# A change to a kernel

A Trainium2 kernel in raw Bass. Each change is traced through the code before it is run; then its result is given, and at the end why.

## The inputs

From the reference program:

~~~python
kernel_name = 'mk_gnn_resnorm_d1_gnn_r8_97a9ef'
~~~

The reference program's inputs, by name, type and shape:

~~~text
x: float32 [6250, 128]
src: int32 [206250]
dst: int32 [206250]
edge_type_6: int32 [206250]
node_type_3: int32 [6250]
L0_gnn_Wk: float32 [2, 3, 128, 128]
L0_gnn_Wq: float32 [2, 3, 128, 128]
L0_gnn_Wv: float32 [2, 3, 128, 128]
L0_gnn_Wa: float32 [2, 3, 128, 128]
L0_gnn_pri: float32 [2, 8, 6]
L0_gnn_Watt: float32 [2, 8, 6, 16, 16]
L0_gnn_Wmsg: float32 [2, 8, 6, 16, 16]
L0_gnn_skip: float32 [2, 3]
~~~

## The kernel

This version passes the check below. Parts that the changes do not touch are left out, as marked.

~~~python
from contextlib import ExitStack
import concourse.bass as bass
from concourse import mybir
ALU = mybir.AluOpType
ACT = mybir.ActivationFunctionType
F32 = mybir.dt.float32
BF16 = mybir.dt.bfloat16
I32 = mybir.dt.int32
X_AXIS = mybir.AxisListType.X
P = 128
N, D, H = 6250, 128, 8
HD = D // H
NT, ET, L = 3, 6, 2
E = 206250
EPS = 1e-5
BIG = 2.0 ** 100
TE = P
CT = P // H
QT = 4
NQ = CT // QT
NCH = -(-E // (TE * CT))
TILES = NCH * CT
NG = -(-TILES // P)
FULL = E // TE
REST = E - FULL * TE
GL = TILES - (NG - 1) * P
NPAD = 6400
NB = 256
NBLK = NPAD // NB
XT = -(-N // P)
XR = N - (XT - 1) * P
ROW = 2 * D
M_A, M_C, M_D, M_AM, M_CM, M_DM, M_W = 0, 129, 257, 385, 513, 641, 770
R_A, R_C, R_CR, R_AR, R_W = 0, 16, 32, 48, 128
STEPS = [
    "run_max_fwd", "run_max", "max_edges", "max_carry", "max_left", "max_right_in", "max_right_top",
    "max_right", "max_carry_on", "max_pick", "max_picked", "max_first", "max_all", "shifted",
    "alpha_arg", "run_sum_fwd", "run_sum", "sum_edges", "sum_carry_in", "sum_carry", "sum_left",
    "sum_right_in", "sum_right_top", "sum_right", "sum_pick", "sum_picked", "sum_first", "sum_all",
    "sum_inverse", "weights", "acc_factor",
]
K_DVE = len(STEPS)
PE_STEPS = ["max_rows", "max_cols", "sum_rows", "sum_cols", "weights_e", "factor_cols"]
K_PE = len(PE_STEPS)
# ... lines 45 to 78 stand in the diff
    with ExitStack() as kept:
        def sb(name, shape, dt=F32, ctx=kept):
            return ctx.enter_context(nc.sbuf_tensor(name, shape, dt))
        def sem(name):
            return kept.enter_context(nc.semaphore(name))
        banks = [kept.enter_context(nc.psum_tensor(f"bank{i}", [P, 512], F32)) for i in range(8)]
# ... lines 85 to 91 stand in the diff
        tile_sel = sb("tile_sel", [P, CT])
        head_sel = sb("head_sel", [P, H])
        head_rep = sb("head_rep", [H, P])
# ... lines 95 to 101 stand in the diff
            "w_in", "bd_zero", "bd_scaled", "masked", "tables_kv", "kvq_done", "kv_sb", "q_sb", "tables_mm", "evac_act",
            "evac_dve", "query_out", "acc_zero")}
        node_sems["table_out"] = [sem(f"table_out_{i}") for i in range(2)]
        edge_sems = edge_semaphores(sem)
        out_sems = {n: sem(n) for n in (
            "wa_in", "neg_exp", "gates", "wa_scaled", "h_masked", "mixed", "x_new", "x_rows", "rows_t",
# ... lines 108 to 117 stand in the diff
        src_i = sb("src_i", [P, NG, TE], I32, ctx)
        et_i = sb("et_i", [P, NG, TE], I32, ctx)
        dst_f = sb("dst_f", [P, NG, TE], F32, ctx)
        row_f = sb("row_f", [P, NG, TE], F32, ctx)
# ... lines 122 to 127 stand in the diff
        last_i = sb("last_i", [NCH, CT + 1], I32, ctx)
        goes_on = sb("goes_on", [NCH, CT], F32, ctx)
        whole = sb("whole", [NCH, CT], F32, ctx)
        rowm = sb("rowm", [NCH, R_W], F32, ctx)
        filled = sem("filled")
        edges_in = sem("edges_in")
        x_loaded = sem("x_loaded")
        ntype_in = sem("ntype_in")
        dst_padded = sem("dst_padded")
        ends_in = sem("ends_in")
        windows_in = sem("windows_in")
        ident_step = sem("ident_step")
        consts = sem("consts")
        prep = sem("prep")
        turned = sem("turned")
        put = sem("put")
        rows_made = sem("rows_made")
        masks_out = sem("masks_out")
        sels = sem("sels")
        places_made = sem("places_made")
        def tiles_view(a, g0, g1):
            return a[g0 * P * TE:g1 * P * TE].rearrange("(g p e) -> p g e", p=P, e=TE)
        with nc.Block() as block:
            @block.sync
            def _(sp):
                sp.dma_start(x_in[:, 0:XT - 1, :], x[0:(XT - 1) * P, :].rearrange("(b p) f -> p b f", p=P)).then_inc(x_loaded, 16)
                sp.dma_start(x_in[0:XR, XT - 1, :], x[(XT - 1) * P:N, :]).then_inc(x_loaded, 16)
                sp.wait_ge(filled, 4)
                g = (NG - 1) * P
                for tile, a in ((dst_i, dst), (src_i, src), (et_i, etype)):
                    sp.dma_start(tile[:, 0:NG - 1, :], tiles_view(a, 0, NG - 1)).then_inc(edges_in, 16)
                    sp.dma_start(tile[0:FULL - g, NG - 1, :], a[g * TE:FULL * TE].rearrange("(p e) -> p e", e=TE)).then_inc(edges_in, 16)
                    sp.dma_start(tile[FULL - g:FULL - g + 1, NG - 1, 0:REST], a[FULL * TE:E].rearrange("(p e) -> p e", p=1)).then_inc(edges_in, 16)
                sp.dma_start(ntype_i[:, :], ntype.rearrange("(a n) -> a n", a=1).to_broadcast([P, N])).then_inc(ntype_in, 16)
                sp.wait_ge(edges_in, 16 * 9)
                sp.dma_start(dst_pad[0:g, :].rearrange("(g p) e -> p g e", p=P), dst_i[:, 0:NG - 1, :]).then_inc(dst_padded, 16)
                sp.dma_start(dst_pad[g:TILES, :], dst_i[0:GL, NG - 1, :]).then_inc(dst_padded, 16)
                sp.wait_ge(dst_padded, 32)
                with nc.allow_non_contiguous_dma(reason="one node of each tile, once"):
                    by_chunk = dst_pad.rearrange("(c t) e -> c t e", t=CT)
                    sp.dma_start(first_i[:, :], by_chunk[:, :, 0]).then_inc(ends_in, 16)
                    sp.dma_start(last_i[:, 1:CT + 1], by_chunk[:, :, TE - 1]).then_inc(ends_in, 16)
                    sp.dma_start(last_i[1:NCH, 0:1], by_chunk[0:NCH - 1, CT - 1:CT, TE - 1]).then_inc(ends_in, 16)
                    sp.dma_start(windows[0:1, :], dst_pad[:, 0:1].rearrange("t a -> a t")).then_inc(windows_in, 16)
                sp.wait_ge(prep, 15)
                sp.dma_start(edge_masks[0:g, :].rearrange("(g p) m -> p g m", p=P), masks[:, 0:NG - 1, :]).then_inc(masks_out, 16)
                sp.dma_start(edge_masks[g:TILES, :], masks[0:GL, NG - 1, :]).then_inc(masks_out, 16)
                sp.wait_ge(places_made, 1)
                sp.dma_start(places[0:g, :].rearrange("(g p) m -> p g m", p=P), rel_h[:, 0:NG - 1, :]).then_inc(masks_out, 16)
# ... lines 177 to 183 stand in the diff
                pool.memset(dst_i[:, :, :], N).then_inc(filled, 1)
                pool.memset(src_i[:, :, :], 0).then_inc(filled, 1)
                pool.memset(et_i[:, :, :], 0).then_inc(filled, 1)
                pool.memset(last_i[:, :], -1).then_inc(filled, 1)
                pool.memset(ident[:, :], 0.0).then_inc(ident_step, 1)
                pool.memset(head_rep[:, :], 0.0).then_inc(ident_step, 1)
                pool.memset(head_exp[:, :], 0.0).then_inc(ident_step, 1)
                pool.memset(head_sum[:, :], 0.0).then_inc(ident_step, 1)
                pool.wait_ge(ident_step, 4)
                mid = head_sum[:, P - H:P]
                pool.memset(mid, 1.0).then_inc(ident_step, 1)
                pool.affine_select(out=ident[:, :], in_=ident[:, :], compare_op=ALU.not_equal, fill=1.0,
                                   base=0, pattern=[[-1, P]], channel_multiplier=1).then_inc(consts, 1)
                v = head_rep[:, :].rearrange("p (t h) -> p t h", h=H)
                pool.affine_select(out=v, in_=v, compare_op=ALU.not_equal, fill=1.0, base=0,
                                   pattern=[[0, CT], [-1, H]], channel_multiplier=1).then_inc(consts, 1)
                v = head_exp[:, :].rearrange("p (h d) -> p h d", h=H)
                pool.affine_select(out=v, in_=v, compare_op=ALU.not_equal, fill=1.0, base=0,
                                   pattern=[[-1, H], [0, HD]], channel_multiplier=1).then_inc(consts, 1)
                pool.wait_ge(ident_step, 5)
                pool.affine_select(out=mid, in_=mid, compare_op=ALU.is_ge, fill=0.0, base=0,
                                   pattern=[[-HD, H]], channel_multiplier=1).then_inc(ident_step, 1)
# ... lines 206 to 215 left out
            def _(dve):
# ... lines 217 to 224 left out
                first = dst_f[:, :, 0:1].to_broadcast([P, NG, TE])
                last = dst_f[:, :, TE - 1:TE].to_broadcast([P, NG, TE])
# ... lines 227 to 254 left out
            def _(pe):
                pe.wait_ge(consts, 1)
                pe.wait_ge(x_loaded, 32)
                for g in range(NT_GROUPS):
                    if g >= 2:
                        pe.wait_ge(put, g - 1)
                    for k, b in enumerate(range(g * 4, min(g * 4 + 4, XT))):
                        n = P if b < XT - 1 else XR
                        last = nc.tensor.transpose(banks[g % 2][:, k * P:k * P + n], x_in[0:n, b, :], ident[0:n, 0:n])
# ... lines 264 to 272 left out
            def _(act):
# ... lines 274 to 285 left out
NT_GROUPS = -(-XT // 4)
def tables(nc, l, s, banks, x_t, acc, ntype_b, Wk, Wq, Wv, pri, Watt, Wmsg, table, queries):
    HALF = ET // 2 * D
    with ExitStack() as ctx:
        def sb(name, shape, dt=F32):
            return ctx.enter_context(nc.sbuf_tensor(f"tab_{name}_{l}", shape, dt))
# ... lines 292 to 302 left out
        with nc.Block() as block:
            @block.sync
            def _(sp):
# ... lines 306 to 327 left out
            def _(pool):
# ... lines 329 to 331 left out
            def _(dve):
# ... lines 333 to 360 left out
            def _(pe):
                t_ = nc.tensor
                pe.wait_ge(s["w_in"], 16 * loads * (l + 1))
                pe.wait_ge(s["bd_scaled"], l + 1)
                def block_of(b, reuse):
# ... lines 366 to 369 left out
                    for i, w in enumerate((wk, wv)):
                        for t in range(NT):
                            last = t_.matmul(kv_ps[:, i * NB:(i + 1) * NB], w[:, t, :], masked[:, t, :], start=(t == 0), stop=(t == NT - 1))
                    last.then_inc(s["tables_kv"], 1)
                    for i in range(2):
                        for t in range(NT):
                            last = t_.matmul(q_ps[:, i * D:(i + 1) * D], masked[:, t, i * P:(i + 1) * P], wq[:, t, :], start=(t == 0), stop=(t == NT - 1))
# ... lines 377 to 391 left out
            def _(act):
                a = nc.scalar
                def block_of(b, reuse):
# ... lines 395 to 399 left out
                    if reuse:
                        act.wait_ge(s["query_out"], (blocks(b) * 16))
                    a.activation(q_rows[:, :, :], q_ps[:, 0:2 * D].rearrange("p (i f) -> p i f", i=2), ACT.Copy).then_inc(s["q_sb"], 1)
                    for i in range(2):
                        for hf in range(2):
                            act.wait_ge(s["tables_mm"], blocks(b) * 8 + (i * 4 + hf + 1))
                            if hf == 0 and reuse:
                                act.wait_ge(s["table_out"][i], (blocks(b) * 16))
                            a.activation(rows[:, i, 3 * hf:3 * hf + 3, 0, :], tab_ps[hf][:, 0:HALF].rearrange("p (t f) -> p t f", f=D), ACT.Copy).then_inc(s["evac_act"], 1)
                block_of(0, l > 0)
                with act.Fori(1, NBLK) as b:
                    block_of(b, True)
def edge_semaphores(sem):
    one = ["onehot_dist", "onehot", "spread_dist", "spread_made", "q_spread", "q_spread_sb", "keys_t", "products",
           "scores", "messages",
           "summed", "added", "stat_steps", "pe_steps", "act_steps", "carry_init"]
# ... lines 416 to 425 stand in the diff
            return ctx.enter_context(nc.sbuf_tensor(f"edge_{name}_{l}", shape, dt))
        ix = [sb(f"ix{p}", [P, 2 * CT], I32) for p in range(2)]
# ... lines 428 to 434 stand in the diff
        spread = [sb(f"spread{i}", [P, QT, TE]) for i in range(2)]
        dist_s = [sb(f"dist_s{i}", [P, QT * TE], BF16) for i in range(2)]
        qe = [sb(f"qe{i}", [P, QT * TE]) for i in range(2)]
        prod = [sb(f"prod{i}", [P, QT * TE]) for i in range(2)]
        msg = sb("msg", [P, CT, D])
        wave = {n: sb(n, [P, TE]) for n in ("max_f", "max_b", "max_1", "max_2", "shift", "ea", "sum_f", "sum_b", "sum_1", "sum_2", "inv", "wts")}
        wts_e = sb("wts_e", [P, P])
# ... lines 442 to 444 left out
        state = [sb(f"state{i}", [H, CT + 1]) for i in range(2)]
        right = [sb(f"right{i}", [H, CT]) for i in range(2)]
        sides = [sb(f"sides{i}", [H, 2, CT]) for i in range(2)]
        alpha_arg = sb("alpha_arg", [H, 1])
        alpha = sb("alpha", [H, 1])
        factor = sb("factor", [H, 1])
        kt_ps, qe_ps, ag_ps, chunk_ps = banks[0:2], banks[2:4], banks[4:6], banks[6:8]
        def scores_t(ch):
            return chunk_ps[ch.par][:, 0:P]
        def wts_ps(ch):
            return chunk_ps[ch.par][:, P:2 * P]
        def rows_ps(ch, i):
            return chunk_ps[ch.par][0:H, 2 * P + 32 * i:2 * P + 32 * i + 2 * CT]
        def cols_ps(ch, i):
            return chunk_ps[ch.par][:, 2 * P + 64 + 32 * i:2 * P + 64 + 32 * i + 2 * CT]
        def factor_ps(ch):
            return chunk_ps[ch.par][:, 3 * P:3 * P + 1]
        K_ADD = CT + 1
        def stat(ch, name):
            return ch.all * K_DVE + (STEPS.index(name) + 1)
        def pe_stat(ch, name):
# ... lines 466 to 475 stand in the diff
                regs = [sp.alloc_register(f"sp_window_{l}_{k}") for k in range(QT)]
# ... lines 477 to 487 stand in the diff
                    if was:
                        sp.wait_ge(s["spread_made"], was.quarters(NQ - 1))
                    sp.dma_start(pl[p][:, :], places[bass.ds(ch.c * CT, CT), :].rearrange("(a t) e -> a (t e)", a=1).to_broadcast([P, CT * TE])).then_inc(s["places_in"][p], 16)
                    sp.dma_start(tm[p][:, :], tile_masks[bass.ds(ch.c, 1), :].to_broadcast([H, R_W])).then_inc(s["masks_in"][p], 16)
                    for q in range(NQ):
                        if was:
                            sp.wait_ge(s["q_spread"], was.quarters(q))
                        sp.load(regs, windows[0:1, bass.ds(ch.c * CT + q * QT, QT)])
                        for k in range(QT):
                            w = sp.snap(regs[k], min_val=0, max_val=N)
                            sp.dma_start(qw[p][:, q * QT + k, :], queries[bass.ds(w, TE), :]).then_inc(s["queries_in"][p][q], 16)
                over_chunks(sp, l, body)
            @block.gpsimd
            def _(pool):
# ... lines 502 to 508 stand in the diff
                        if was:
# ... lines 510 to 517 stand in the diff
                a = nc.scalar
# ... lines 519 to 525 stand in the diff
                    wait(act, s["onehot"], ch.quarters(q) - 2)
                    for k in range(QT):
                        j = q * QT + k
                        last = a.activation(dist[q % 2][:, k, :], ramp[:, :], ACT.Abs, bias=rel[:, j:j + 1], scale=-1.0)
                    last.then_inc(s["onehot_dist"], 1)
                    act.wait_ge(s["onehot_dist"], ch.quarters(q))
                    a.activation(onehot[ch.par][:, q * QT:(q + 1) * QT, :], dist[q % 2][:, :, :], ACT.Relu, bias=1.0, scale=-1.0).then_inc(s["onehot"], 1)
                def build_spread(ch, q, first):
                    if q == 0:
                        act.wait_ge(s["places_in"][ch.par], (ch.use + 1) * 16)
                    wait(act, s["spread_made"], ch.quarters(q) - 2)
                    a.activation(dist_s[q % 2][:, :], pl[ch.par][:, q * QT * TE:(q + 1) * QT * TE], ACT.Abs, bias=lane[:, 0:1]).then_inc(s["spread_dist"], 1)
                    act.wait_ge(s["spread_dist"], ch.quarters(q))
                    if not first:
                        act.wait_ge(s["q_spread"], ch.quarters(q) - 2)
                    a.activation(spread[q % 2][:, :, :].rearrange("p k e -> p (k e)"), dist_s[q % 2][:, :], ACT.Relu, bias=1.0, scale=-1.0).then_inc(s["spread_made"], 1)
                def query_out(ch, q, first):
                    act.wait_ge(s["q_spread"], ch.quarters(q))
                    if not first:
# ... lines 545 to 561 stand in the diff
                        a.activation(wave["ea"][:, :], wave["shift"][:, :], ACT.Exp).then_inc(s["act_steps"], 1)
# ... lines 563 to 580 stand in the diff
                t_ = nc.tensor
                def spread_queries(ch, q, first):
                    pe.wait_ge(s["spread_made"], ch.quarters(q))
                    pe.wait_ge(s["queries_in"][ch.par][q], (ch.use + 1) * (16 * QT))
                    if not first:
                        pe.wait_ge(s["q_spread_sb"], ch.quarters(q) - 2)
                    for k in range(QT):
# ... lines 588 to 598 stand in the diff
                    for k in range(QT):
                        j = q * QT + k
                        last = t_.matmul(scores_t(ch), head_sum[:, P - H - H * j:2 * P - H - H * j], prod[q % 2][:, k * TE:(k + 1) * TE],
                                         start=(j == 0), stop=(j == CT - 1))
                    last.then_inc(s["scores"], 1)
                def sum_messages(ch, q, first):
                    pe.wait_ge(s["messages"], ch.quarters(q))
                    pe.wait_ge(s["onehot"], ch.quarters(q))
                    if not first:
                        done = (ch.all * K_ADD + (1 + (q - 1) * QT)) if q >= 2 else ((ch.all - 1) * K_ADD + (1 + (q + NQ - 1) * QT))
                        pe.wait_ge(s["added"], done)
                    for k in range(QT):
                        last = t_.matmul(ag_ps[q % 2][:, k * TE:(k + 1) * TE], msg[:, q * QT + k, :], onehot[ch.par][:, q * QT + k, :], start=True, stop=True)
                    last.then_inc(s["summed"], 1)
                def to_rows(ch, i, step):
                    pe.wait_ge(s["stat_steps"], stat(ch, step))
                    t_.matmul(rows_ps(ch, i), head_sel[:, :], ends[i][:, :, :].rearrange("p a t -> p (a t)"), start=True, stop=True).then_inc(s["pe_steps"], 1)
                def to_cols(ch, i, step):
# ... lines 617 to 664 stand in the diff
                    dve.wait_ge(s["keys_t"], ch.quarters(q))
                    dve.wait_ge(s["q_spread_sb"], ch.quarters(q))
                    wait(dve, s["scores"], ch.quarters(q) - 2)
                    v.tensor_tensor(prod[q % 2][:, :], kt_ps[q % 2][:, :], qe[q % 2][:, :], ALU.mult).then_inc(s["products"], 1)
                def message(ch, q):
                    w = wts_e[:, q * QT * H:(q + 1) * QT * H].rearrange("p (k h) -> p k h", h=H).unsqueeze(3).to_broadcast([P, QT, H, HD])
# ... lines 671 to 691 stand in the diff
                    m, t = em[ch.par], tm[ch.par]
                    W = wave
                    f = R_W // 2
                    def own(name):
                        next(more, None)
                        dve.wait_ge(s["stat_steps"], stat(ch, name))
                    def rev(ap, n=TE, o=0):
                        return ap[:, o + n - 1:(o - 1 if o else None):-1]
                    fwd_a = m[:, M_A:M_A + TE]
                    dve.wait_ge(s["carry_init"], ch.all + 2 * (l + 1))
                    dve.wait_ge(s["masks_in"][ch.par], (ch.use + 1) * 32)
                    dve.wait_ge(s["scores"], ch.quarters(NQ - 1))
                    v.tensor_tensor_scan(W["max_f"][:, :], fwd_a, scores_t(ch), -BIG, ALU.add, ALU.max).then_inc(s["stat_steps"], 1)
                    own("run_max_fwd")
                    v.tensor_tensor_scan(rev(W["max_b"]), rev(m, TE, M_A + 1), rev(W["max_f"]), -BIG, ALU.add, ALU.max).then_inc(s["stat_steps"], 1)
                    own("run_max")
                    v.tensor_tensor(ends[0][:, :, :], W["max_b"][:, 0:TE:TE - 1].unsqueeze(2).to_broadcast([P, 2, CT]),
                                    tile_sel[:, :].unsqueeze(1).to_broadcast([P, 2, CT]), ALU.mult).then_inc(s["stat_steps"], 1)
                    yield
                    dve.wait_ge(s["pe_steps"], pe_stat(ch, "max_rows"))
                    v.tensor_tensor_scan(state[0][:, 1:CT + 1], t[:, R_A:R_A + CT], rows_ps(ch, 0)[:, CT:2 * CT], state[0][:, 0:1], ALU.add, ALU.max).then_inc(s["stat_steps"], 1)
                    own("max_carry")
                    v.tensor_tensor(sides[0][:, 0, :], state[0][:, 0:CT], t[:, R_C:R_C + CT], ALU.add).then_inc(s["stat_steps"], 1)
                    v.tensor_tensor(right[0][:, :], t[:, R_CR:R_CR + CT], rows_ps(ch, 0)[:, 1:CT + 1], ALU.add).then_inc(s["stat_steps"], 1)
                    own("max_right_in")
                    v.tensor_tensor(right[0][:, :], right[0][:, :], state[0][:, 1:CT + 1], ALU.max).then_inc(s["stat_steps"], 1)
                    own("max_right_top")
                    v.tensor_tensor_scan(rev(sides[0][:, 1, :], CT), rev(t, CT, R_AR), rev(right[0], CT), -BIG, ALU.add, ALU.max).then_inc(s["stat_steps"], 1)
                    v.tensor_copy(state[0][:, 0:1], state[0][:, CT:CT + 1]).then_inc(s["stat_steps"], 1)
                    yield
                    dve.wait_ge(s["pe_steps"], pe_stat(ch, "max_cols"))
                    v.tensor_tensor(picked[0][:, :, :], cols_ps(ch, 0).rearrange("p (a t) -> p a t", a=2), tile_sel[:, :].unsqueeze(1).to_broadcast([P, 2, CT]), ALU.mult).then_inc(s["stat_steps"], 1)
                    own("max_pick")
                    v.tensor_reduce(cols[0][:, :], picked[0][:, :, :], X_AXIS, ALU.add).then_inc(s["stat_steps"], 1)
# ... lines 726 to 739 left out
                                    tile_sel[:, :].unsqueeze(1).to_broadcast([P, 2, CT]), ALU.mult).then_inc(s["stat_steps"], 1)
                    v.tensor_tensor(state[1][:, 0:1], state[1][:, 0:1], alpha[:, :], ALU.mult).then_inc(s["stat_steps"], 1)
# ... lines 742 to 744 left out
                    v.tensor_tensor_scan(state[1][:, 1:CT + 1], t[:, f + R_A:f + R_A + CT], rows_ps(ch, 1)[:, CT:2 * CT], state[1][:, 0:1], ALU.mult, ALU.add).then_inc(s["stat_steps"], 1)
                    own("sum_carry")
                    v.tensor_tensor(sides[1][:, 0, :], state[1][:, 0:CT], t[:, f + R_C:f + R_C + CT], ALU.mult).then_inc(s["stat_steps"], 1)
                    v.tensor_tensor(right[1][:, :], t[:, f + R_CR:f + R_CR + CT], rows_ps(ch, 1)[:, 1:CT + 1], ALU.mult).then_inc(s["stat_steps"], 1)
                    own("sum_right_in")
                    v.tensor_tensor(right[1][:, :], right[1][:, :], state[1][:, 1:CT + 1], ALU.add).then_inc(s["stat_steps"], 1)
                    own("sum_right_top")
                    v.tensor_tensor_scan(rev(sides[1][:, 1, :], CT), rev(t, CT, f + R_AR), rev(right[1], CT), 0.0, ALU.mult, ALU.max).then_inc(s["stat_steps"], 1)
                    yield
                    dve.wait_ge(s["pe_steps"], pe_stat(ch, "sum_cols"))
                    v.tensor_tensor(picked[1][:, :, :], cols_ps(ch, 1).rearrange("p (a t) -> p a t", a=2), tile_sel[:, :].unsqueeze(1).to_broadcast([P, 2, CT]), ALU.mult).then_inc(s["stat_steps"], 1)
                    own("sum_pick")
                    v.tensor_reduce(cols[1][:, :], picked[1][:, :, :], X_AXIS, ALU.add).then_inc(s["stat_steps"], 1)
                    own("sum_picked")
                    v.scalar_tensor_tensor(W["sum_1"][:, :], m[:, M_CM:M_CM + TE], cols[1][:, 0:1], W["sum_b"][:, :], ALU.mult, ALU.add).then_inc(s["stat_steps"], 1)
                    own("sum_first")
                    v.scalar_tensor_tensor(W["sum_2"][:, :], m[:, M_DM:M_DM + TE], cols[1][:, 1:2], W["sum_1"][:, :], ALU.mult, ALU.max).then_inc(s["stat_steps"], 1)
                    own("sum_all")
                    v.reciprocal(W["inv"][:, :], W["sum_2"][:, :]).then_inc(s["stat_steps"], 1)
                    own("sum_inverse")
                    v.tensor_tensor(W["wts"][:, :], W["ea"][:, :], W["inv"][:, :], ALU.mult).then_inc(s["stat_steps"], 1)
                    v.tensor_tensor(factor[:, :], state[1][:, 0:1], W["inv"][0:H, 0:1], ALU.mult).then_inc(s["stat_steps"], 1)
                    own("acc_factor")
# ... lines 768 to 796 stand in the diff
                over_chunks(dve, l, body)
def node_out(nc, l, s, banks, x_t, acc, ntype_b, ident, Wa, skip, x, out):
    last_layer = l == L - 1
    with ExitStack() as ctx:
        def sb(name, shape, dt=F32):
            return ctx.enter_context(nc.sbuf_tensor(f"out_{name}_{l}", shape, dt))
        wa = sb("wa", [P, NT, D])
# ... lines 804 to 807 left out
        w_h = sb("w_h", [P, NT, D])
        w_x = sb("w_x", [P, NT, D])
        masked = [sb(f"masked{i}", [P, 2 * NT, NB]) for i in range(2)]
        fresh = sb("fresh", [P, NB])
        rows = sb("x_rows", [P, D])
        resid = sb("resid", [P, D])
# ... lines 814 to 821 left out
        with nc.Block() as block:
            @block.sync
            def _(sp):
# ... lines 825 to 840 left out
            def _(dve):
# ... lines 842 to 894 left out
            def _(act):
# ... lines 896 to 918 left out
            def _(pe):
                t_ = nc.tensor
                pe.wait_ge(s["wa_scaled"], 2 * NT * (l + 1))
                def block_of(b, i, full=True):
# ... lines 923 to 925 left out
                    for k in range(2 * NT):
                        w = w_h[:, k, :] if k < NT else w_x[:, k - NT, :]
                        last = t_.matmul(mix_ps[i][:, 0:NB], w, masked[i][:, k, :], start=(k == 0), stop=(k == 2 * NT - 1))
# ... lines 929 to 959 left out
~~~

## The check

Each version is built for the chip and then run in the instruction-level simulator with its race detector on. The run must end, and the outputs must be finite and agree with the reference within bounds. A version can fail by a data race, a semaphore race, a deadlock, NaN or inf, wrong values, a read of memory that it has not written, or a refusal by the build. The simulator fills memory that was never written with NaN and refuses most reads of bytes that still belong to an earlier tile. The race detector takes semaphore waits and drains, with what follows from them, as order. Queue order serves between TensorE's matmuls and transposes, except in the row-tile case below; on another engine it does not order a compute instruction's write after an earlier compute instruction's read, whatever the distance. It also counts as data races, when nothing orders them, two engines on one PSUM bank and 32-partition quadrant, reads included; two matmuls from different row tiles of one tiling mode into one bank and quadrant; and two Pool instructions in which different Q7 cores both read or both write the same 16 partitions, the cores being counted from each operand's start partition. A wait on an engine's compute instruction covers its earlier compute instructions. Most reads of SBUF or PSUM bytes last written under another tensor's name are refused, padding included.

## Change 1, to the kernel above

~~~diff
--- before.py
+++ after.py
@@ -45,34 +45,42 @@
 ACT_STEPS = ["alpha", "exps", "weights_sb"]
 K_ACT = len(ACT_STEPS)
 class Chunk:
-    def __init__(self, l, c, par, half):
-        self.c, self.par, self.half = c, par, half
-        self.all = l * NCH + c
-        self.use = l * ((NCH + 1 - par) // 2) + half
+    def __init__(self, l, turn, k):
+        self.l, self.turn, self.k = l, turn, k
+        self.c = turn * 6 + k
+        self.par, self.tri = k % 2, k % 3
+        self.all = l * NCH + self.c
+        self.use = l * -(-(NCH - self.par) // 2) + (turn * 3 + k // 2)
+        self.use3 = l * -(-(NCH - self.tri) // 3) + (turn * 2 + k // 3)
     def quarters(self, q):
         return self.all * NQ + (q + 1)
+    def before(self, n):
+        if isinstance(self.turn, int) and self.c < n:
+            return None
+        return Chunk(self.l, self.turn, self.k - n)
 def wait(eng, sem, value):
     if not (isinstance(value, int) and value <= 0):
         eng.wait_ge(sem, value)
 def over_chunks(eng, l, body):
-    def at(c):
-        return Chunk(l, c, c % 2, c // 2) if 0 <= c < NCH else None
-    def step(c):
-        body(at(c), at(c - 1), at(c - 2), at(c + 1))
-    pairs = (NCH - 4) // 2
-    assert NCH % 2 == 1
-    for c in range(3):
-        step(c)
-    with eng.Fori(0, pairs) as i:
-        c = [Chunk(l, i * 2 + k, k % 2, i + k // 2) for k in range(6)]
-        body(c[3], c[2], c[1], c[4])
-        body(c[4], c[3], c[2], c[5])
-    for c in range(2 * pairs + 3, NCH + 2):
-        step(c)
+    def step(turn, k):
+        chunks = [Chunk(l, turn, n) for n in (k, k - 1, k - 2, k + 1)]
+        if isinstance(turn, int):
+            chunks = [ch if 0 <= ch.c < NCH else None for ch in chunks]
+        body(*chunks)
+    peeled = 3
+    turns = (NCH - 1 - peeled) // 6
+    for k in range(peeled):
+        step(0, k)
+    with eng.Fori(0, turns) as turn:
+        for k in range(6):
+            step(turn, peeled + k)
+    for c in range(peeled + 6 * turns, NCH + 2):
+        step(0, c)
 def hgt_kernel(nc, x, src, dst, etype, ntype, Wk, Wq, Wv, Wa, pri, Watt, Wmsg, skip, out):
     table = nc.dram_tensor("kv_table", [NPAD * ET, ROW], F32).ap()
     queries = nc.dram_tensor("queries", [NPAD, D], F32).ap()
     dst_pad = nc.dram_tensor("dst_pad", [TILES, TE], I32).ap()
+    edge_rows = nc.dram_tensor("edge_rows", [P, NCH, 2 * CT], I32).ap()
     places = nc.dram_tensor("places", [TILES, TE], BF16).ap()
     edge_masks = nc.dram_tensor("edge_masks", [TILES, M_W], BF16).ap()
     tile_masks = nc.dram_tensor("tile_masks", [NCH, R_W], F32).ap()
@@ -85,7 +93,6 @@
         x_t = sb("x_t", [P, NPAD])
         acc = sb("acc", [P, NPAD])
         ntype_b = sb("ntype_b", [P, NPAD], BF16)
-        edge_ix = sb("edge_ix", [P, NCH, 2 * CT], I32)
         windows = sb("windows", [1, TILES], I32)
         ident = sb("ident", [P, P])
         ramp = sb("ramp", [P, TE])
@@ -95,7 +102,7 @@
         head_exp = sb("head_exp", [H, P])
         head_sum = sb("head_sum", [P, 2 * P - H])
         lane = sb("lane", [P, 1])
-        prepare(nc, sb, sem, banks, x, src, dst, etype, ntype, x_t, ntype_b, edge_ix, windows, ident,
+        prepare(nc, sb, sem, banks, x, src, dst, etype, ntype, x_t, ntype_b, edge_rows, windows, ident,
                 ramp, tile_sel, head_sel, head_rep, head_exp, head_sum, lane, dst_pad, places, edge_masks,
                 tile_masks)
         node_sems = {n: sem(n) for n in (
@@ -108,10 +115,10 @@
             "resid", "stats", "aggr", "root", "norm_step", "normed", "stored")}
         for l in range(L):
             tables(nc, l, node_sems, banks, x_t, acc, ntype_b, Wk, Wq, Wv, pri, Watt, Wmsg, table, queries)
-            edges(nc, l, edge_sems, banks, acc, edge_ix, windows, ident, ramp, tile_sel, head_sel,
+            edges(nc, l, edge_sems, banks, acc, edge_rows, windows, ident, ramp, tile_sel, head_sel,
                   head_rep, head_exp, head_sum, lane, table, queries, places, edge_masks, tile_masks)
             node_out(nc, l, out_sems, banks, x_t, acc, ntype_b, ident, Wa, skip, x, out)
-def prepare(nc, sb, sem, banks, x, src, dst, etype, ntype, x_t, ntype_b, edge_ix, windows, ident, ramp,
+def prepare(nc, sb, sem, banks, x, src, dst, etype, ntype, x_t, ntype_b, edge_rows, windows, ident, ramp,
             tile_sel, head_sel, head_rep, head_exp, head_sum, lane, dst_pad, places, edge_masks, tile_masks):
     with ExitStack() as ctx:
         dst_i = sb("dst_i", [P, NG, TE], I32, ctx)
@@ -122,6 +129,7 @@
         rel_f = sb("rel_f", [P, NG, TE], F32, ctx)
         rel_h = sb("rel_h", [P, NG, TE], BF16, ctx)
         ntype_i = sb("ntype_i", [P, N], I32, ctx)
+        edge_ix = sb("edge_ix", [P, NCH, 2 * CT], I32, ctx)
         masks = sb("masks", [P, NG, M_W], BF16, ctx)
         x_in = sb("x_in", [P, XT, D], F32, ctx)
         first_i = sb("first_i", [NCH, CT], I32, ctx)
@@ -177,7 +185,9 @@
                 sp.dma_start(places[g:TILES, :], rel_h[0:GL, NG - 1, :]).then_inc(masks_out, 16)
                 sp.wait_ge(rows_made, 9)
                 sp.dma_start(tile_masks[:, :], rowm[:, :]).then_inc(masks_out, 16)
-                sp.wait_ge(masks_out, 80)
+                sp.wait_ge(put, NT_GROUPS + NG)
+                sp.dma_start(edge_rows[:, :, :], edge_ix[:, :, :]).then_inc(masks_out, 16)
+                sp.wait_ge(masks_out, 96)
                 sp.wait_ge(windows_in, 16)
             @block.gpsimd
             def _(pool):
@@ -416,10 +426,10 @@
     s = {n: sem(n) for n in one}
     for n in ("ix_in", "masks_in", "places_in"):
         s[n] = [sem(f"{n}_{p}") for p in range(2)]
-    for n in ("rows_in", "queries_in"):
-        s[n] = [[sem(f"{n}_{p}_{q}") for q in range(NQ)] for p in range(2)]
+    for n, ring in (("rows_in", 3), ("queries_in", 2)):
+        s[n] = [[sem(f"{n}_{p}_{q}") for q in range(NQ)] for p in range(ring)]
     return s
-def edges(nc, l, s, banks, acc, edge_ix, windows, ident, ramp, tile_sel, head_sel, head_rep, head_exp,
+def edges(nc, l, s, banks, acc, edge_rows, windows, ident, ramp, tile_sel, head_sel, head_rep, head_exp,
           head_sum, lane, table, queries, places, edge_masks, tile_masks):
     with ExitStack() as ctx:
         def sb(name, shape, dt=F32):
@@ -428,7 +438,7 @@
         em = [sb(f"em{p}", [P, M_W], BF16) for p in range(2)]
         tm = [sb(f"tm{p}", [H, R_W]) for p in range(2)]
         pl = [sb(f"pl{p}", [P, CT * TE], BF16) for p in range(2)]
-        kv = [sb(f"kv{p}", [P, CT, ROW]) for p in range(2)]
+        kv = [sb(f"kv{p}", [P, CT, ROW]) for p in range(3)]
         qw = [sb(f"qw{p}", [P, CT, D]) for p in range(2)]
         onehot = [sb(f"onehot{p}", [P, CT, TE]) for p in range(2)]
         dist = [sb(f"dist{i}", [P, QT, TE], BF16) for i in range(2)]
@@ -466,10 +476,6 @@
             return ch.all * K_PE + (PE_STEPS.index(name) + 1)
         def act_stat(ch, name):
             return ch.all * K_ACT + (ACT_STEPS.index(name) + 1)
-        def old(ch):
-            if isinstance(ch.c, int) and ch.c < 2:
-                return None
-            return Chunk(l, ch.c - 2, ch.par, ch.half - 1)
         with nc.Block() as block:
             @block.sync
             def _(sp):
@@ -477,11 +483,11 @@
                 def body(ch, prev, older, nxt):
                     if ch is None:
                         return
-                    p, was = ch.par, old(ch)
+                    p, was = ch.par, ch.before(2)
                     if was:
                         sp.wait_ge(s["keys_t"], was.quarters(NQ - 1))
                         sp.wait_ge(s["onehot"], was.quarters(NQ - 1))
-                    sp.dma_start(ix[p][:, :], edge_ix[:, bass.ds(ch.c, 1), :].rearrange("p a k -> p (a k)")).then_inc(s["ix_in"][p], 16)
+                    sp.dma_start(ix[p][:, :], edge_rows[:, bass.ds(ch.c, 1), :].rearrange("p a k -> p (a k)")).then_inc(s["ix_in"][p], 16)
                     if was:
                         sp.wait_ge(s["stat_steps"], stat(was, STEPS[-1]))
                     sp.dma_start(em[p][:, :], edge_masks[bass.ds(ch.c * CT, CT), :].rearrange("t (a m) -> t a m", a=1).to_broadcast([CT, H, M_W])).then_inc(s["masks_in"][p], 16)
@@ -502,7 +508,7 @@
                 def body(ch, prev, older, nxt):
                     if ch is None:
                         return
-                    p, was = ch.par, old(ch)
+                    p, was = ch.par, ch.before(3)
                     pool.wait_ge(s["ix_in"][p], (ch.use + 1) * 16)
                     pool.nop(nofuse=True)
                     for q in range(NQ):
@@ -510,8 +516,8 @@
                             pool.wait_ge(s["messages"], was.quarters(q))
                             pool.nop(nofuse=True)
                         for j in range(q * QT, (q + 1) * QT):
-                            pool.indirect_dma_start(kv[p][:, j, :], None, table[:, :],
-                                                    bass.IndirectOffsetOnAxis(ap=ix[p][:, j:j + 1], axis=0)).then_inc(s["rows_in"][p][q], 16)
+                            pool.indirect_dma_start(kv[ch.tri][:, j, :], None, table[:, :],
+                                                    bass.IndirectOffsetOnAxis(ap=ix[p][:, j:j + 1], axis=0)).then_inc(s["rows_in"][ch.tri][q], 16)
                 over_chunks(pool, l, body)
             @block.scalar
             def _(act):
@@ -519,7 +525,7 @@
                 def build(ch, q):
                     if q == 0:
                         act.wait_ge(s["ix_in"][ch.par], (ch.use + 1) * 16)
-                    was = old(ch)
+                    was = ch.before(2)
                     if was:
                         act.wait_ge(s["summed"], was.quarters(q))
                     rel = ix[ch.par][:, CT:2 * CT].bitcast(F32)
@@ -545,17 +551,18 @@
                         act.wait_ge(s["products"], ch.quarters(q) - 2)
                     a.activation(qe[q % 2][:, :], qe_ps[q % 2][:, :], ACT.Copy).then_inc(s["q_spread_sb"], 1)
                 def body(ch, prev, older, nxt):
-                    first = prev is None and older is None
-                    if ch and first:
+                    first = ch is not None and not ch.before(1)
+                    if first:
                         build_spread(ch, 0, True)
                         build_spread(ch, 1, True)
-                    if prev:
-                        build(prev, 0)
-                        build(prev, 1)
-                    if ch:
-                        query_out(ch, 0, first)
+                        query_out(ch, 0, True)
+                    if ch:
                         query_out(ch, 1, first)
                         build_spread(ch, 2, False)
+                    if prev:
+                        build(prev, 0)
+                    if ch:
+                        query_out(ch, 2, False)
                     if prev:
                         act.wait_ge(s["stat_steps"], stat(prev, "alpha_arg"))
                         a.activation(alpha[:, :], alpha_arg[:, :], ACT.Exp).then_inc(s["act_steps"], 1)
@@ -563,18 +570,19 @@
                     if ch:
                         build_spread(ch, 3, False)
                     if prev:
-                        build(prev, 2)
-                        build(prev, 3)
-                    if ch:
-                        query_out(ch, 2, False)
+                        build(prev, 1)
+                    if ch:
+                        query_out(ch, 3, False)
                     if prev:
                         act.wait_ge(s["pe_steps"], pe_stat(prev, "weights_e"))
                         a.activation(wts_e[:, :], wts_ps(prev), ACT.Copy).then_inc(s["act_steps"], 1)
-                    if ch:
-                        query_out(ch, 3, False)
+                        build(prev, 2)
                     if nxt:
                         build_spread(nxt, 0, False)
+                        query_out(nxt, 0, False)
                         build_spread(nxt, 1, False)
+                    if prev:
+                        build(prev, 3)
                 over_chunks(act, l, body)
             @block.tensor
             def _(pe):
@@ -588,11 +596,11 @@
                         last = t_.matmul(qe_ps[q % 2][:, k * TE:(k + 1) * TE], qw[ch.par][:, q * QT + k, :], spread[q % 2][:, k, :], start=True, stop=True)
                     last.then_inc(s["q_spread"], 1)
                 def turn_keys(ch, q, first):
-                    pe.wait_ge(s["rows_in"][ch.par][q], (ch.use + 1) * (16 * QT))
+                    pe.wait_ge(s["rows_in"][ch.tri][q], (ch.use3 + 1) * (16 * QT))
                     if not first:
                         pe.wait_ge(s["products"], ch.quarters(q) - 2)
                     for k in range(QT):
-                        last = t_.transpose(kt_ps[q % 2][:, k * TE:(k + 1) * TE], kv[ch.par][:, q * QT + k, 0:D], ident[:, :])
+                        last = t_.transpose(kt_ps[q % 2][:, k * TE:(k + 1) * TE], kv[ch.tri][:, q * QT + k, 0:D], ident[:, :])
                     last.then_inc(s["keys_t"], 1)
                 def sum_heads(ch, q):
                     pe.wait_ge(s["products"], ch.quarters(q))
@@ -617,48 +625,54 @@
                     pe.wait_ge(s["stat_steps"], stat(ch, step))
                     t_.matmul(cols_ps(ch, i), head_rep[:, :], sides[i][:, :, :].rearrange("p a t -> p (a t)"), start=True, stop=True).then_inc(s["pe_steps"], 1)
                 def body(ch, prev, older, nxt):
-                    first = prev is None and older is None
-                    begun = older is not None and isinstance(older.c, int) and older.c == 0
-                    if older:
-                        sum_messages(older, 0, begun)
-                        sum_messages(older, 1, begun)
+                    first = ch is not None and not ch.before(1)
+                    if first:
+                        spread_queries(ch, 0, True)
+                        turn_keys(ch, 0, True)
                     if prev:
                         to_rows(prev, 0, "max_edges")
+                    if ch:
+                        spread_queries(ch, 1, first)
+                        turn_keys(ch, 1, first)
+                        sum_heads(ch, 0)
+                    if prev:
                         to_cols(prev, 0, "max_right")
                     if older:
                         sum_messages(older, 2, False)
+                    if ch:
+                        turn_keys(ch, 2, False)
+                        spread_queries(ch, 2, False)
+                        sum_heads(ch, 1)
+                    if older:
                         sum_messages(older, 3, False)
-                    if ch:
-                        spread_queries(ch, 0, first)
-                        spread_queries(ch, 1, first)
-                        turn_keys(ch, 0, first)
-                        sum_heads(ch, 0)
                     if prev:
                         to_rows(prev, 1, "sum_edges")
                         to_cols(prev, 1, "sum_right")
                     if ch:
-                        turn_keys(ch, 1, first)
-                        spread_queries(ch, 2, False)
-                        sum_heads(ch, 1)
+                        turn_keys(ch, 3, False)
+                        spread_queries(ch, 3, False)
+                        sum_heads(ch, 2)
                     if prev:
                         pe.wait_ge(s["stat_steps"], stat(prev, "weights"))
                         t_.transpose(wts_ps(prev), wave["wts"][:, :], ident[:, :]).then_inc(s["pe_steps"], 1)
-                    if ch:
-                        spread_queries(ch, 3, False)
-                    if prev:
                         pe.wait_ge(s["stat_steps"], stat(prev, "acc_factor"))
                         pe.wait_ge(s["act_steps"], act_stat(prev, "weights_sb"))
                         t_.matmul(factor_ps(prev), head_exp[:, :], factor[:, :], start=True, stop=True).then_inc(s["pe_steps"], 1)
                     if ch:
-                        turn_keys(ch, 2, False)
-                        sum_heads(ch, 2)
-                        turn_keys(ch, 3, False)
                         sum_heads(ch, 3)
+                    if prev:
+                        begun = not prev.before(1)
+                        sum_messages(prev, 0, begun)
+                        sum_messages(prev, 1, begun)
+                    if nxt:
+                        spread_queries(nxt, 0, False)
+                        turn_keys(nxt, 0, False)
                 over_chunks(pe, l, body)
             @block.vector
             def _(dve):
                 v = nc.vector
-                regs = [dve.alloc_register(f"dve_window_{l}_{k}") for k in range(QT)]
+                regs = [dve.alloc_register(f"dve_window_{l}_{k}") for k in range(CT)]
+                carried_reg = dve.alloc_register(f"dve_carried_{l}")
                 for i in range(2):
                     v.memset(state[i][:, 0:1], -BIG if i == 0 else 0.0).then_inc(s["carry_init"], 1)
                 def product(ch, q):
@@ -671,21 +685,22 @@
                     was = ch.quarters(q) - NQ
                     wait(dve, s["summed"], was)
                     v.tensor_tensor(msg[:, q * QT:(q + 1) * QT, :].rearrange("p k (h d) -> p k h d", h=H),
-                                    kv[ch.par][:, q * QT:(q + 1) * QT, D:2 * D].rearrange("p k (h d) -> p k h d", h=H), w, ALU.mult).then_inc(s["messages"], 1)
+                                    kv[ch.tri][:, q * QT:(q + 1) * QT, D:2 * D].rearrange("p k (h d) -> p k h d", h=H), w, ALU.mult).then_inc(s["messages"], 1)
+                def add(ch, j, at):
+                    q, k = j // QT, j % QT
+                    if k == 0:
+                        dve.wait_ge(s["summed"], ch.quarters(q))
+                    dve.wait_ge(s["added"], ch.all * K_ADD + (1 + j))
+                    v.tensor_tensor(acc[:, bass.ds(at[j], TE)], acc[:, bass.ds(at[j], TE)], ag_ps[q % 2][:, k * TE:(k + 1) * TE], ALU.add).then_inc(s["added"], 1)
                 def adds(ch):
-                    for q in range(NQ):
-                        dve.load(regs, windows[0:1, bass.ds(ch.c * CT + q * QT, QT)])
-                        at = [dve.snap(r, min_val=0, max_val=N) for r in regs]
-                        dve.wait_ge(s["summed"], ch.quarters(q))
-                        for k in range(QT):
-                            dve.wait_ge(s["added"], ch.all * K_ADD + (1 + q * QT + k))
-                            v.tensor_tensor(acc[:, bass.ds(at[k], TE)], acc[:, bass.ds(at[k], TE)], ag_ps[q % 2][:, k * TE:(k + 1) * TE], ALU.add).then_inc(s["added"], 1)
-                            yield
+                    dve.load(regs, windows[0:1, bass.ds(ch.c * CT, CT)])
+                    at = [dve.snap(r, min_val=0, max_val=N) for r in regs]
+                    for j in range(CT):
+                        yield add(ch, j, at)
                 def carried(ch):
-                    dve.load(regs[0:1], windows[0:1, bass.ds(ch.c * CT, 1)])
-                    w = dve.snap(regs[0], min_val=0, max_val=N)
+                    w = dve.snap(carried_reg, min_val=0, max_val=N)
                     dve.wait_ge(s["pe_steps"], pe_stat(ch, "factor_cols"))
-                    if not (isinstance(ch.c, int) and ch.c == 0):
+                    if ch.before(1):
                         dve.wait_ge(s["added"], ch.all * K_ADD)
                     v.tensor_tensor(acc[:, bass.ds(w, 1)], acc[:, bass.ds(w, 1)], factor_ps(ch), ALU.mult).then_inc(s["added"], 1)
                 def stats(ch, more):
@@ -768,29 +783,28 @@
                     v.tensor_copy(state[1][:, 0:1], state[1][:, CT:CT + 1]).then_inc(s["carry_init"], 1)
                     yield
                 def body(ch, prev, older, nxt):
+                    if prev:
+                        dve.load([carried_reg], windows[0:1, bass.ds(prev.c * CT, 1)])
                     more = adds(older) if older else iter(())
                     parts = stats(prev, more) if prev else iter(range(6))
                     next(parts)
+                    if ch:
+                        product(ch, 0)
+                    next(parts)
+                    if ch:
+                        product(ch, 1)
+                    next(parts)
+                    if ch:
+                        product(ch, 2)
                     next(parts)
                     next(parts)
-                    if ch:
-                        product(ch, 0)
-                    next(parts)
-                    next(parts)
-                    if ch:
-                        product(ch, 1)
                     next(parts)
                     for _ in more:
                         pass
                     if prev:
                         dve.wait_ge(s["act_steps"], act_stat(prev, "weights_sb"))
-                        message(prev, 0)
-                        message(prev, 1)
-                    if ch:
-                        product(ch, 2)
-                    if prev:
-                        message(prev, 2)
-                        message(prev, 3)
+                        for q in range(NQ):
+                            message(prev, q)
                         carried(prev)
                     if ch:
                         product(ch, 3)
~~~

### Trace

1. Diff by hunk.
   - `Chunk`/`over_chunks`: six-chunk turns, new `tri`, `use3`, `before`.
   - Top level and `prepare`: `edge_ix` becomes a scoped tensor and DRAM `edge_rows` holds it; `masks_out` goes from 80 to 96.
   - `edge_semaphores`: `rows_in` gets three rings; `kv` gets three buffers.
   - SP: `was = ch.before(2)`, ix loaded from `edge_rows`.
   - Pool: gather into `kv[ch.tri]`, guarded by `before(3)`.
   - ACT: `build`, `build_spread` and `query_out` reordered.
   - PE: `sum_messages`, `turn_keys`, `spread_queries` and `sum_heads` reordered.
   - DVE: 16 window registers plus `carried_reg`, products moved earlier, messages grouped.

2. Loop bounds. E = 206250 and TE*CT = 2048, so NCH = 101. `turns = (101 - 1 - 3) // 6` = 16, so the loop runs c = 3..98, and the tail runs `range(99, 103)`. The last loop trip (turn 15, k = 8) has nxt c = 99. Step 102 has only older = 100. Every chunk from 0 to 100 appears once as ch, prev and older.

3. Counts per ring. `use` for par 0 adds 51 per layer and for par 1 adds 50; `use3` adds 34, 34, 33 for tri 0, 1, 2. At turn 0, k = 9: use = 4 = 9 // 2 and use3 = 3 = 9 // 3. `ch.before(3)` at turn 0, k = 3 gives k = 0, so no negative modulus appears. These agree with the waits that use them.

4. Space. The global tensors sum to about 73.6 KB per partition without `edge_ix`. The edge tensors, with `kv` at 3 × 16384 = 49152, sum to about 127 KB. The total near 201 KB is well under about 208 KiB. The third `kv` adds 16384 and the removal of `edge_ix` gives back 101 × 128 = 12928.

5. `edge_rows`: written before it is read? The new line `sp.wait_ge(put, NT_GROUPS + NG)` precedes the store, and `sp.wait_ge(masks_out, 96)` counts six DMAs of 16: two masks, two places, one tile_masks, one edge_rows. The full count means the data has landed, as the Trainium skill's DMA page states. The writers of `edge_ix` with `put` are left out, so that increment is taken as it stands.

6. Three `kv` buffers. The pool waits for `messages` of chunk c - 3 before overwriting `kv[tri]`; the keys half is covered, since `products` come after `keys_t`, and messages come later still on DVE. PE waits `rows_in[ch.tri][q] >= (use3 + 1) * 64`. That closes.

7. DVE part count. The new body calls `next(parts)` six times: once, then after products 0 and 1, then three after product 2. The idle iterator is `range(6)`, so it is not exhausted. The eighth add and earlier need quarters 0 and 1 of older, summed at the end of the PE's previous step. Add j = 8 falls in part 3 at the visible `own` calls and needs quarter 2, which PE issues after `to_cols(prev, 0, "max_right")`, fed by part 2. No cycle there.

8. Chunk banks. `sum_heads(ch, 0)` now runs early, in the bank of older. It waits on `products` of ch quarter 0, which DVE issues after `carried(older)`, the last reader of `factor_ps(older)`. Covered.

9. ACT's new tail. The order in a step is now: `build(prev, 2)`, then `build_spread(nxt, 0, False)`, `query_out(nxt, 0, False)`, `build_spread(nxt, 1, False)`, and only then `build(prev, 3)`. Before the change both `build(prev, 2)` and `build(prev, 3)` stood ahead of the nxt work. Does anything that feeds nxt need `build(prev, 3)`?

10. What feeds nxt: `build_spread(ch, 0)` begins with `act.wait_ge(s["places_in"][ch.par], (ch.use + 1) * 16)`. That increment comes only from the `pl[p]` DMA on SP. SP's body for a chunk with `was = ch.before(2)` first runs `sp.wait_ge(s["keys_t"], was.quarters(NQ - 1))` and `sp.wait_ge(s["onehot"], was.quarters(NQ - 1))`, then the ix DMA, then the `stat_steps` wait, then em, then the `spread_made` wait, and only then the `pl[p]` DMA. SP's waits stand in its own program order.

11. Numbers for step c = 1, layer 0. prev = 0, nxt = 2.
    - SP chunks 0 and 1 have `before(2)` = None, so both load without waits; `places_in[0]` reaches 16.
    - SP chunk 2: `before(2)` is chunk 0, since 2 < 2 is false. It waits `onehot >= 0 * 4 + 4 = 4`.
    - ACT step 0 has no prev, so it builds nothing; `onehot` is 0. It runs `build_spread(1, 0)`, `query_out(1, 0)`, `build_spread(1, 1)` from chunk 1's data.
    - ACT step 1 runs `build(0, 0)`, `build(0, 1)`, `build(0, 2)`, so `onehot` reaches 3. Then `build_spread(2, 0, False)` waits `places_in[0] >= (1 + 1) * 16 = 32`.
    - `places_in[0]` stays 16 until SP passes `onehot >= 4`. The fourth increment is `build(0, 3)`, behind the wait on ACT's queue.

12. Could another increment help? `onehot` is incremented only in `build`, called only by ACT. `places_in` is incremented only by SP's pl DMA for that parity. Chunk 2 has par 0, and chunk 1's DMA goes to `places_in[1]`. The other engines can neither pass SP nor ACT. ACT's queue is strict FIFO in the Trainium skill's PSUM page, so `build(0, 3)` cannot overtake. The cycle is closed: ACT waits for SP, SP waits for ACT.

13. Does ACT get that far? Its earlier waits in step 1 are `q_spread` of chunk 1, `alpha_arg` and `weights_e` of chunk 0, all served by PE and DVE from chunks 0 and 1. Should an earlier wait stall, the result would still be a hang.

14. Remaining places. DVE now allocates 17 registers per layer; the Trainium skill does not say how many an engine has, so a refusal is a small remaining possibility. No certain race shows before step 1.

15. Weighing. The circular wait between `build_spread(nxt, 0, False)` ahead of `build(prev, 3)` on ACT and the `onehot` wait ahead of the places load on SP holds on every schedule, at the second step of the first layer. Forecast: the kernel stops in a deadlock, with ACT at `places_in[0] >= 32` and SP at `onehot >= 4`.

Verdict before the run: it deadlocks (chance of passing: 3 in 100).

### Result

The version deadlocked.

~~~text
DeadlockException: Deadlock detected!
simulate(): machine quiescent with 5 timeline(s) still parked — deadlock:
  Core 0: ACT waits for SP, SP waits for ACT.
  The program has branches, so an instruction said to be still to come may never run.
  Core 0: ACT is stuck at I-3175 (EventSemaphore, just before kernel.py:543): places_in_0 (Sem151) is 16 and must be >= 32. SP I-879 (DMACopy, kernel.py:496) would add 16, but comes 2 instructions after I-875, where SP is stuck; 10 more instructions would add to it.
  Core 0: SP is stuck at I-875 (DMACopy, kernel.py:490): onehot (Sem132) is 3 and must be >= 4. ACT I-3194 (Activation, kernel.py:538) would add 1, but comes 13 instructions after I-3175, where ACT is stuck; 84 more instructions would add to it.
  Core 0: PE is stuck at I-4228 (EventSemaphore, just before kernel.py:596): spread_made (Sem134) is 8 and must be >= 9. ACT I-3179 (Activation, kernel.py:547) would add 1, but comes 3 instructions after I-3175, where ACT is stuck; 79 more instructions would add to it.
  Core 0: PL is stuck at I-2477 (EventSemaphore, just before kernel.py:519): ix_in_0 (Sem147) is 16 and must be >= 32. SP I-875 (DMACopy, kernel.py:490) would add 16, but SP is stuck at it; 10 more instructions would add to it.
  Core 0: DVE is stuck at I-5783 (EventSemaphore, just before kernel.py:682): keys_t (Sem137) is 8 and must be >= 9. PE I-4238 (Matmult, kernel.py:603) would add 1, but comes 9 instructions after I-4228, where PE is stuck; 79 more instructions would add to it.
~~~

## Trying a fix

Steps 9 to 12 found it: ACT parks at `places_in_0` 16 of 32 in `build_spread(nxt, 0, False)`, SP at `onehot` 3 of 4, whose increment is `build(prev, 3)`. That build must precede the nxt work; SP's wait must stay, protecting `ix`.

~~~diff
--- before.py
+++ after.py
@@ -578,10 +578,9 @@
                         a.activation(wts_e[:, :], wts_ps(prev), ACT.Copy).then_inc(s["act_steps"], 1)
                         build(prev, 2)
+                        build(prev, 3)
                     if nxt:
                         build_spread(nxt, 0, False)
                         query_out(nxt, 0, False)
                         build_spread(nxt, 1, False)
-                    if prev:
-                        build(prev, 3)
                 over_chunks(act, l, body)
             @block.tensor
~~~

`build(prev, 3)` needs only `summed` of two chunks before prev, already produced in the previous step, so `onehot` reaches 4 and SP can load places for nxt. Counts and space are unchanged. From step 2 on, DVE's adds meet PE's `sum_messages(older, 2)` and the third `kv` buffer, neither yet exercised; the visible waits close, but left-out lines in `stats` leave a second deadlock possible. Chance of passing: 87 in 100.

The patched version passed the check.

The run confirms that `build(prev, 3)` ahead of the nxt work cures the hang (not run on a chip). It takes back one reordering of the change, the place of that build on ACT's queue, and keeps the rest. "must precede" is too strong: SP could instead load both `pl` and the first quarter of `qw` before the `onehot` wait, which guards `ix`. Moving `pl` alone would not do, because `query_out(nxt, 0, False)` waits for `q_spread`, which PE gives only after `queries_in`, and SP issues those loads behind the same wait. "needs only `summed`" is false: that build also waits on ACT's own `onehot` and `onehot_dist`. The doubt about `stats` rested on left-out lines.

## Why change 1 failed

An engine may not wait for a load whose issuing queue first waits for an increment that stands later in the waiting engine's own program. The rule comes from the code and message. SP's wait also stands in the passing kernel, where ACT ran `build(prev, 3)` before the nxt work. A chip would hang too (not run): the Trainium skill's hang page lists unsatisfiable semaphore waits as a cause.

The trace in hindsight. The forecast was right, by the real cause; step 11 decided it and step 12 closed the cycle.

Step 7 is false in "Add j = 8 falls in part 3 at the visible `own` calls": parts 1 and 2 print five calls and part 3 prints only `max_pick`, so the visible ones reach j = 5. Where j = 8 falls rests on left-out lines.

Step 5 took the `put` increments on left-out lines. Step 4's totals include left-out tensors. Step 13's list of earlier waits is incomplete: `build(prev, 0)` also waits for `ix_in[0]`, which SP serves, and `query_out` for `products`. Its doubt is settled: ACT did reach `build_spread`. Step 14's register doubt is settled too: the program was built, and the patched version keeps the 17 registers.

To carry over. When work for the next chunk is moved ahead of work for the previous one on an engine, list the waits that stand before the load feeding it on the issuing queue, and check that none needs an increment from the work now placed behind.
